# A change to a kernel

A Trainium2 kernel in raw Bass. Each change is traced through the code before it is run; then its result is given, and at the end why.

## The inputs

The reference program's inputs, by name, type and shape:

~~~text
r_dense_features: float32 [512, 128]
ids: int32 [512, 26]
tbl_0: float32 [1000, 128]
tbl_1: float32 [1000, 128]
tbl_2: float32 [12500, 128]
tbl_3: float32 [125000, 128]
tbl_4: float32 [1000, 128]
tbl_5: float32 [1250, 128]
tbl_6: float32 [12500, 128]
tbl_7: float32 [1000, 128]
tbl_8: float32 [12500, 128]
tbl_9: float32 [12500, 128]
tbl_10: float32 [1250, 128]
tbl_11: float32 [12500, 128]
tbl_12: float32 [1000, 128]
tbl_13: float32 [1250, 128]
tbl_14: float32 [1250, 128]
tbl_15: float32 [1000, 128]
tbl_16: float32 [1000, 128]
tbl_17: float32 [12500, 128]
tbl_18: float32 [12500, 128]
tbl_19: float32 [1250, 128]
tbl_20: float32 [1250, 128]
tbl_21: float32 [12500, 128]
tbl_22: float32 [1250, 128]
tbl_23: float32 [1000, 128]
tbl_24: float32 [1000, 128]
tbl_25: float32 [1250, 128]
W_top1: float32 [479, 512]
b_top1: float32 [512]
W_top2: float32 [512, 256]
b_top2: float32 [256]
W_top3: float32 [256, 1]
~~~

## The kernel

This version passes the check below.

~~~python
import concourse.bass as bass
from concourse import mybir
from contextlib import ExitStack
P = 128
D = 128
TILES = 4
NF = 27
SLOTS = (NF - 1) // 2
NPAIR = NF * SLOTS
ZC = 3
ZP = NPAIR // ZC
H1, H2 = 512, 256
N1, N2 = H1 // P, H2 // P
QUADS = 4
QG = P // QUADS
HALVES = 2
GH = QG // HALVES
TR = 125
ROWS = [1000, 1000, 12500, 125000, 1000, 1250, 12500, 1000, 12500, 12500, 1250, 12500, 1000, 1250,
        1250, 1000, 1000, 12500, 12500, 1250, 1250, 12500, 1250, 1000, 1000, 1250]
N_ONEHOT = 10
ONEHOT = sorted(range(len(ROWS)), key=lambda f: ROWS[f])[:N_ONEHOT]
GATHERED = [f for f in range(len(ROWS)) if f not in ONEHOT]
ORDER = [0] + [1 + f for f in ONEHOT + GATHERED]
GRP = 4
GROUPS = [GATHERED[i:i + GRP] for i in range(0, len(GATHERED), GRP)]
KMAX = max(ROWS[f] for f in ONEHOT) // TR
KH = KMAX // 2
WARM = 11
TB = 3
RING = 2
SCHEDULE = """
    onehot onehot group onehot dense onehot group group onehot onehot group onehot group
    onehot onehot group group onehot group group gram group gram group gram group gram gram
    gram group mlp1 mlp2 group mlp1 mlp3 group group mlp2 gram gram mlp3 mlp1 mlp2 mlp3 mlp1
    mlp2 mlp3
"""
OHB = 4
IDK = N_ONEHOT + 1
C_ID = 0
C_NEG = C_ID + P
C_FAR = C_NEG + KMAX
C_LAST = C_FAR + SLOTS
C_END = C_LAST + SLOTS
def partner(k, i):
    if i == k:
        return NF - 1
    return k if k < i <= k + SLOTS else k + SLOTS
def build(nc, dense, ids, ids_rows, tables, consts, pick, w1z, w1d, b1, w2, b2, w3, z_dram, out):
    f32, f32r, i32, f16 = mybir.dt.float32, mybir.dt.float32r, mybir.dt.int32, mybir.dt.float16
    ALU, ACT = mybir.AluOpType, mybir.ActivationFunctionType
    counts = {kind: 0 for kind in ("dense", "onehot", "group", "gram", "mlp1", "mlp2", "mlp3")}
    steps = []
    for kind in SCHEDULE.split():
        n = counts[kind]
        counts[kind] += 1
        of = {"dense": (), "group": divmod(n, len(GROUPS)), "gram": divmod(n, HALVES)}
        steps.append((kind, *of.get(kind, (n,))))
    moves = [s for s in steps if s[0] in ("dense", "onehot", "group")]
    EARLY = len([s for s in steps[:steps.index(("gram", 0, 0))] if s in moves])
    by_dve = [n for n, s in enumerate(moves) if s[0] == "group" and s[2] % 2 == 0]
    with ExitStack() as ctx:
        def sb(name, shape, dt=f32):
            return ctx.enter_context(nc.sbuf_tensor(name, shape, dt))
        def sem(name):
            return ctx.enter_context(nc.semaphore(name))
        ids_sb = sb("ids_sb", [P, TILES, len(ROWS)], i32)
        const_sb = sb("const_sb", [P, C_END])
        dense_sb = sb("dense_sb", [P, TILES, D])
        dense_t = sb("dense_t", [D, TILES, P])
        emb = sb("emb", [P, TILES, len(GATHERED), D])
        cols = sb("cols", [D, TILES, P, NF])
        ids_row = sb("ids_row", [N_ONEHOT, TILES * P], i32)
        ids_near = sb("ids_near", [TR, TB, TILES * P])
        ids_f16 = sb("ids_f16", [IDK, TILES * P], f16)
        pick_sb = sb("pick_sb", [IDK, N_ONEHOT, TR], f16)
        table = sb("table", [TR, TB, KMAX, D])
        table_hi = sb("table_hi", [TR, 2, KMAX, D], f32r)
        table_lo = sb("table_lo", [TR, 2, KMAX, D], f32r)
        onehot = sb("onehot", [TR, OHB, KH, TILES * P], f32r)
        distance = sb("distance", [TR, 2, TILES * P])
        z = sb("z", [P, 2, SLOTS, QG])
        zt = sb("zt", [P, 2, QUADS, ZC, QG])
        w1z_sb = sb("w1z_sb", [P, ZC, H1])
        w1d_sb = sb("w1d_sb", [D, H1])
        w2_sb = sb("w2_sb", [P, N1, H2])
        b2_sb = sb("b2_sb", [P, N2])
        w3_sb = sb("w3_sb", [P, N2])
        h1 = sb("h1", [P, N1, P])
        h2 = sb("h2", [P, N2, P])
        y_sb = sb("y_sb", [P, TILES])
        warm = sb("warm", [P, 512], mybir.dt.bfloat16)
        unread = sb("unread", [1, 1])
        def bank(name):
            return ctx.enter_context(nc.psum_tensor(name, [P, 512], f32))
        ring = [bank(f"ring{i}") for i in range(RING)]
        gram = [bank(f"gram{i}") for i in range(HALVES)]
        h1_ps = [bank(f"h1_ps{i}") for i in range(2)]
        h2_ps = [bank(f"h2_ps{i}") for i in range(N2)]
        id_ps = h2_ps
        ident = const_sb[:, C_ID:C_ID + P]
        s_ids, s_const, s_dense, s_w1, s_w2 = map(sem, ("s_ids", "s_const", "s_dense", "s_w1", "s_w2"))
        s_gather = [[sem(f"s_gather{t}_{g}") for g in range(len(GROUPS))] for t in range(TILES)]
        s_table = [sem(f"s_table{i}") for i in range(TB)]
        s_idrow, s_pick, s_idone, s_id16, s_idb = map(sem, ("s_idrow", "s_pick", "s_idone", "s_id16", "s_idb"))
        s_near_ids = sem("s_near_ids")
        s_hi0 = sem("s_hi0")
        s_hi, s_lo = sem("s_hi"), sem("s_lo")
        s_oh, s_oha = sem("s_oh"), sem("s_oha")
        s_dist = sem("s_dist")
        s_ohused = sem("s_ohused")
        s_full = sem("s_full")
        s_act, s_dve = sem("s_act"), sem("s_dve")
        s_warm = sem("s_warm")
        s_clear = sem("s_clear")
        s_ones = sem("s_ones")
        s_gram = sem("s_gram")
        s_near, s_far, s_z = sem("s_near"), sem("s_far"), sem("s_z")
        s_store = [sem(f"s_store{i}") for i in range(2)]
        s_zt = [sem(f"s_zt{i}") for i in range(2)]
        s_h1m, s_h1 = sem("s_h1m"), sem("s_h1")
        s_h1d = sem("s_h1d")
        s_h2m, s_h2, s_h2d = sem("s_h2m"), sem("s_h2"), sem("s_h2d")
        s_ym, s_y, s_out = sem("s_ym"), sem("s_y"), sem("s_out")
        def bank_of(n):
            if n < EARLY:
                return (ring + h1_ps)[n % (RING + 2)]
            return ring[(n - EARLY) % RING]
        def bank_free(n):
            at = max((m for m in range(n) if bank_of(m) is bank_of(n)), default=None)
            return None if at is None else empties(at)
        def empties(n):
            if n in by_dve:
                return s_dve, by_dve.index(n) + 1
            return s_act, n + 1 - len([m for m in by_dve if m < n])
        def filled(n):
            if moves[n][0] == "onehot":
                return s_ohused, 2 * (moves[n][1] + 1)
            return s_full, len([m for m in moves[:n + 1] if m[0] != "onehot"])
        def high_part(j):
            return (s_hi, j) if j else (s_hi0, 1)
        def ktiles(j):
            return ROWS[ONEHOT[j]] // TR
        def column_out(n):
            s = moves[n]
            if s[0] == "group":
                at = 1 + N_ONEHOT + GRP * s[2]
                return cols[:, s[1], :, at:at + len(GROUPS[s[2]])].rearrange("d p f -> d f p")
            return cols[:, :, :, 0 if s[0] == "dense" else 1 + s[1]]
        def column_in(n):
            s = moves[n]
            if s[0] == "group":
                k = len(GROUPS[s[2]])
                return bank_of(n)[:, 0:k * P].rearrange("d (f p) -> d f p", p=P)
            return bank_of(n)[:, :].rearrange("d (t p) -> d t p", p=P)
        def pair_rows(t):
            rows = z_dram[t].rearrange("(q i) k g -> q (i k) g", q=QUADS)[:, 0:NPAIR]
            return rows.rearrange("q (p c) g -> p q (c g)", c=ZC)
        block = ctx.enter_context(nc.Block())
        @block.sync
        def _(sp):
            def load_table(j):
                k = ktiles(j)
                if j >= TB:
                    sp.wait_ge(s_lo, j - TB + 1)
                rows = tables[ONEHOT[j]].rearrange("(p k) d -> p k d", k=k)
                for a, b in ((0, TR // 16 * 16), (TR // 16 * 16, TR)):
                    sp.dma_start(table[a:b, j % TB, 0:k, :], rows[a:b]).then_inc(s_table[j % TB], 16)
            sp.dma_start(ids_sb[:], ids).then_inc(s_ids, 16)
            sp.dma_start(ids_row[:], ids_rows).then_inc(s_idrow, 16)
            load_table(0)
            load_table(1)
            sp.dma_start(dense_sb[:], dense.rearrange("(p t) d -> p t d", t=TILES)).then_inc(s_dense, 16)
            for j in range(2, N_ONEHOT // 2):
                load_table(j)
            sp.dma_start(w1z_sb[0:ZP, :, :], w1z).then_inc(s_w1, 16)
            sp.dma_start(w1z_sb[ZP:ZP + 1, 0, :], b1).then_inc(s_w1, 16)
            sp.dma_start(w1d_sb[:], w1d).then_inc(s_w1, 16)
            sp.dma_start(w2_sb[:], w2.rearrange("(k p) n -> p k n", p=P)).then_inc(s_w2, 16)
            sp.dma_start(b2_sb[:], b2).then_inc(s_w2, 16)
            sp.dma_start(w3_sb[:], w3).then_inc(s_w2, 16)
            for j in range(N_ONEHOT // 2, N_ONEHOT):
                load_table(j)
            sp.wait_ge(s_ones, 1)
            for t in range(TILES):
                sp.wait_ge(s_z, HALVES * (t + 1))
                sp.dma_start(z_dram[t], z[:, t % 2]).then_inc(s_store[t % 2], 16)
                sp.wait_ge(s_store[t % 2], 16 * (t // 2 + 1))
                if t >= 2:
                    sp.wait_ge(s_h1m, 2 * (t - 1))
                sp.dma_start(zt[0:ZP, t % 2].rearrange("p q c g -> p q (c g)"), pair_rows(t)
                             ).then_inc(s_zt[t % 2], 16)
            sp.wait_ge(s_y, TILES)
            sp.dma_start(out.rearrange("(p t) o -> p (t o)", t=TILES), y_sb[:]).then_inc(s_out, 16)
            sp.wait_ge(s_out, 16)
        @block.gpsimd
        def _(pool):
            pool.wait_ge(s_ids, 16)
            for t in range(TILES):
                for n, f in enumerate(GATHERED):
                    nc.gpsimd.indirect_dma_start(
                        emb[:, t, n, :], None, tables[f],
                        bass.IndirectOffsetOnAxis(ap=ids_sb[:, t, f:f + 1], axis=0),
                    ).then_inc(s_gather[t][n // GRP], 16)
        @block.tensor
        def _(pe):
            n = 0
            def spread_ids(j):
                if j >= 2:
                    pe.wait_ge(s_near_ids, j - 1)
                nc.tensor.matmul(id_ps[j % 2][0:TR, :], pick_sb[:, j, :], ids_f16[:], start=True, stop=True
                                 ).then_inc(s_idb, 1)
            def claim():
                if bank_free(n):
                    pe.wait_ge(*bank_free(n))
            pe.wait_ge(s_warm, 1)
            for _ in range(WARM):
                nc.tensor.matmul(ring[0][:, :], warm[:, 0:P], warm[:, :], start=True, stop=True)
            pe.wait_ge(s_pick, 16)
            pe.wait_ge(s_id16, 1)
            spread_ids(0)
            spread_ids(1)
            pe.wait_ge(s_const, 16)
            for s in steps:
                if s[0] == "dense":
                    claim()
                    pe.wait_ge(s_dense, 16)
                    for t in range(TILES):
                        last = nc.tensor.transpose(bank_of(n)[:, t * P:(t + 1) * P], dense_sb[:, t, :], ident)
                    last.then_inc(s_full, 1)
                    n += 1
                elif s[0] == "onehot":
                    j, k = s[1], ktiles(s[1])
                    claim()
                    for half in range(2):
                        rows = range(half * (k // 2), (half + 1) * (k // 2))
                        pe.wait_ge(s_oh, 2 * j + half + 1)
                        for some in (rows[:-1], rows[-1:]):
                            if some == rows[-1:]:
                                pe.wait_ge(s_oha, j + 1)
                            for part in (table_hi, table_lo):
                                pe.wait_ge(*(high_part(j) if part is table_hi else (s_lo, j + 1)))
                                for row in some:
                                    last = nc.tensor.matmul(
                                        bank_of(n)[:, :], part[:, j % 2, row, :],
                                        onehot[:, (2 * j + half) % OHB, row - rows[0], :],
                                        start=(row == 0 and part is table_hi),
                                        stop=(row == k - 1 and part is table_lo))
                        if half == 0:
                            last.then_inc(s_ohused, 1)
                    last.then_inc(s_ohused, 1)
                    if j + 2 < N_ONEHOT:
                        spread_ids(j + 2)
                    n += 1
                elif s[0] == "group":
                    _, t, g = s
                    claim()
                    pe.wait_ge(s_gather[t][g], 16 * len(GROUPS[g]))
                    for i in range(len(GROUPS[g])):
                        last = nc.tensor.transpose(bank_of(n)[:, i * P:(i + 1) * P],
                                                   emb[:, t, GRP * g + i, :], ident)
                    last.then_inc(s_full, 1)
                    n += 1
                elif s[0] == "gram":
                    _, t, half = s
                    if half == 0:
                        at = max(moves.index(("onehot", N_ONEHOT - 1)),
                                 moves.index(("group", t, len(GROUPS) - 1)))
                        for engine in (True, False):
                            pe.wait_ge(*empties(max(m for m in range(at + 1) if (m in by_dve) == engine)))
                    if t == 0:
                        pe.wait_ge(s_clear, 1)
                    else:
                        pe.wait_ge(s_z, HALVES * (t - 1) + half + 1)
                    for g in range(GH):
                        for q in range(QUADS):
                            x = cols[:, t, QG * q + GH * half + g, :]
                            last = nc.tensor.matmul(
                                gram[half][32 * q:32 * q + NF, NF * g:NF * (g + 1)], x, x,
                                start=True, stop=True, tile_position=(0, 32 * q))
                    last.then_inc(s_gram, 1)
                elif s[0] == "mlp1":
                    t = s[1]
                    if t == 0:
                        pe.wait_ge(s_w1, 48)
                        pe.wait_ge(s_w2, 48)
                    if t:
                        pe.wait_ge(s_h1, t)
                        pe.wait_ge(s_h1d, t)
                    for m in range(N1):
                        o = h1_ps[m // 2][:, (m % 2) * P:(m % 2 + 1) * P]
                        nc.tensor.matmul(o, w1d_sb[:, m * P:(m + 1) * P], dense_t[:, t, :],
                                         start=(m % 2 == 0), stop=False, skip_group_check=True)
                    pe.wait_ge(s_zt[t % 2], 16 * (t // 2 + 1))
                    for m in range(N1):
                        o = h1_ps[m // 2][:, (m % 2) * P:(m % 2 + 1) * P]
                        for c in range(ZC):
                            k = ZP + 1 if c == 0 else ZP
                            last = nc.tensor.matmul(o, w1z_sb[0:k, c, m * P:(m + 1) * P],
                                                    zt[0:k, t % 2, :, c, :], start=False,
                                                    stop=(c == ZC - 1), skip_group_check=True)
                        if m % 2:
                            last.then_inc(s_h1m, 1)
                elif s[0] == "mlp2":
                    t = s[1]
                    if t:
                        pe.wait_ge(s_h2, t)
                        pe.wait_ge(s_h2d, t)
                        pe.wait_ge(s_y, t)
                    for c in range(N1):
                        if c == 0:
                            pe.wait_ge(s_h1, t + 1)
                        if c == N1 // 2:
                            pe.wait_ge(s_h1d, t + 1)
                        for m in range(N2):
                            last = nc.tensor.matmul(h2_ps[m][:, 0:P], w2_sb[:, c, m * P:(m + 1) * P],
                                                    h1[:, c, :], start=(c == 0), stop=(c == N1 - 1))
                            if c == N1 - 1:
                                last.then_inc(s_h2m, 1)
                else:
                    t = s[1]
                    for m in range(N2):
                        pe.wait_ge(*((s_h2, t + 1) if m == 0 else (s_h2d, t + 1)))
                        last = nc.tensor.matmul(h2_ps[0][:, P:P + 1], h2[:, m, :], w3_sb[:, m:m + 1],
                                                start=(m == 0), stop=(m == N2 - 1))
                    last.then_inc(s_ym, 1)
        @block.scalar
        def _(act):
            act.dma_start(pick_sb[:], pick).then_inc(s_pick, 16)
            act.dma_start(const_sb[:], consts).then_inc(s_const, 16)
            act.wait_ge(s_warm, 1)
            nc.scalar.activation(unread[:], warm[0:1, 0:1], ACT.Copy)
            def share(j):
                k = ktiles(j)
                act.wait_ge(s_idb, j + 1)
                if j >= TB:
                    act.wait_ge(s_oh, 2 * (j - TB + 1))
                    act.wait_ge(s_dist, 2 * (j - TB + 1))
                nc.scalar.activation(ids_near[:, j % TB, :], id_ps[j % 2][0:TR, :], ACT.Copy
                                     ).then_inc(s_near_ids, 1)
                act.wait_ge(s_near_ids, j + 1)
                if j:
                    act.wait_ge(s_oha, j)
                for half in range(2):
                    row = (half + 1) * (k // 2) - 1
                    nc.scalar.activation(distance[:, half, :], ids_near[:, j % TB, :], ACT.Abs,
                                         bias=const_sb[0:TR, C_NEG + row:C_NEG + row + 1]).then_inc(s_dist, 1)
                if 2 * j >= OHB:
                    act.wait_ge(s_ohused, 2 * (j + 1) - OHB)
                act.wait_ge(s_dist, 2 * (j + 1))
                h = 2 * j % OHB
                nc.scalar.activation(onehot[:, h:h + 2, k // 2 - 1, :], distance[:], ACT.Relu,
                                     bias=1.0, scale=-1.0).then_inc(s_oha, 1)
            def part_hi(j):
                act.wait_ge(s_table[j % TB], 32 * (j // TB + 1))
                if j >= 2:
                    act.wait_ge(s_ohused, 2 * (j - 1))
                nc.scalar.activation(table_hi[:, j % 2, 0:ktiles(j), :], table[:, j % TB, 0:ktiles(j), :],
                                     ACT.Copy).then_inc(s_hi, 1)
            act.wait_ge(s_const, 16)
            share(0)
            n = 0
            for s in steps:
                if s in moves:
                    if s[0] == "dense":
                        act.wait_ge(*filled(n))
                        nc.scalar.activation(dense_t[:], column_in(n), ACT.Copy)
                    if s[0] == "onehot" and s[1] + 1 < N_ONEHOT:
                        part_hi(s[1] + 1)
                        share(s[1] + 1)
                    if n not in by_dve:
                        act.wait_ge(*filled(n))
                        nc.scalar.activation(column_out(n), column_in(n), ACT.Copy).then_inc(s_act, 1)
                    n += 1
                elif s[0] == "mlp1":
                    t = s[1]
                    act.wait_ge(s_h1m, 2 * t + 1)
                    if t:
                        act.wait_ge(s_h2m, N2 * t)
                    nc.scalar.activation(h1[:, 0:2, :], h1_ps[0][:, 0:2 * P].rearrange("p (m b) -> p m b", b=P),
                                         ACT.Relu).then_inc(s_h1, 1)
                elif s[0] == "mlp2":
                    t = s[1]
                    act.wait_ge(s_h2m, N2 * t + 1)
                    if t:
                        act.wait_ge(s_ym, t)
                    nc.scalar.activation(h2[:, 0, :], h2_ps[0][:, 0:P], ACT.Relu,
                                         bias=b2_sb[:, 0:1]).then_inc(s_h2, 1)
        @block.vector
        def _(dve):
            nc.vector.memset(warm[:], 1.0).then_inc(s_warm, 1)
            for half in range(HALVES):
                last = nc.vector.memset(gram[half][:, :], 0.0)
            last.then_inc(s_clear, 1)
            nc.vector.memset(ids_f16[:], 1.0).then_inc(s_idone, 1)
            dve.wait_ge(s_idone, 1)
            dve.wait_ge(s_idrow, 16)
            nc.vector.tensor_copy(ids_f16[0:N_ONEHOT, :], ids_row[:]).then_inc(s_id16, 1)
            nc.vector.memset(zt[96:P], 1.0).then_inc(s_ones, 1)
            def prepare(j):
                k = ktiles(j)
                dve.wait_ge(s_near_ids, j + 1)
                for half in range(2):
                    h = 2 * j + half
                    if h >= OHB:
                        dve.wait_ge(s_ohused, h - OHB + 1)
                    for c in range(k // 2 - 1):
                        row = half * (k // 2) + c
                        last = nc.vector.tensor_scalar(
                            onehot[:, h % OHB, c, :], ids_near[:, j % TB, :], float(row), None, ALU.is_equal)
                    last.then_inc(s_oh, 1)
                    if half == 0:
                        if j == 0:
                            dve.wait_ge(s_table[0], 32)
                            nc.vector.tensor_copy(table_hi[:, 0, 0:k, :], table[:, 0, 0:k, :]
                                                  ).then_inc(s_hi0, 1)
                        dve.wait_ge(s_table[j % TB], 32 * (j // TB + 1))
                        dve.wait_ge(*high_part(j))
                        if j >= 2:
                            dve.wait_ge(s_ohused, 2 * (j - 1))
                        nc.vector.tensor_tensor(table_lo[:, j % 2, 0:k, :], table[:, j % TB, 0:k, :],
                                                table_hi[:, j % 2, 0:k, :].bitcast(f32),
                                                ALU.subtract).then_inc(s_lo, 1)
            prepare(0)
            n = 0
            for s in steps:
                if s[0] == "onehot" and s[1] + 1 < N_ONEHOT:
                    prepare(s[1] + 1)
                if s in moves:
                    if n in by_dve:
                        dve.wait_ge(*filled(n))
                        nc.vector.tensor_copy(column_out(n), column_in(n)).then_inc(s_dve, 1)
                    n += 1
                elif s[0] == "gram":
                    _, t, half = s
                    if t >= 2:
                        dve.wait_ge(s_store[t % 2], 16 * (t // 2))
                    dve.wait_ge(s_gram, HALVES * t + half + 1)
                    g = gram[half][:, 0:GH * NF].rearrange("p (g j) -> p j g", j=NF)
                    o = z[:, t % 2, :, GH * half:GH * (half + 1)]
                    far, last = (const_sb[:, c:c + SLOTS].bitcast(i32).unsqueeze(2).to_broadcast([P, SLOTS, GH])
                                 for c in (C_FAR, C_LAST))
                    nc.vector.tensor_copy(o, g[:, 0:SLOTS, :]).then_inc(s_near, 1)
                    dve.wait_ge(s_near, HALVES * t + half + 1)
                    nc.vector.copy_predicated(o, far, g[:, SLOTS:2 * SLOTS, :]).then_inc(s_far, 1)
                    dve.wait_ge(s_far, HALVES * t + half + 1)
                    nc.vector.copy_predicated(o, last, g[:, NF - 1:NF, :].to_broadcast([P, SLOTS, GH])
                                              ).then_inc(s_z, 1)
                elif s[0] == "mlp1":
                    t = s[1]
                    dve.wait_ge(s_h1m, 2 * t + 2)
                    if t:
                        dve.wait_ge(s_h2m, N2 * t)
                    nc.vector.tensor_scalar(h1[:, 2:4, :], h1_ps[1][:, 0:2 * P].rearrange("p (m b) -> p m b", b=P),
                                            0.0, None, ALU.max).then_inc(s_h1d, 1)
                elif s[0] == "mlp2":
                    t = s[1]
                    dve.wait_ge(s_h2m, N2 * t + 2)
                    if t:
                        dve.wait_ge(s_ym, t)
                    nc.vector.tensor_scalar(h2[:, 1, :], h2_ps[1][:, 0:P], b2_sb[:, 1:2], 0.0,
                                            ALU.add, ALU.max).then_inc(s_h2d, 1)
                elif s[0] == "mlp3":
                    t = s[1]
                    dve.wait_ge(s_ym, t + 1)
                    nc.vector.tensor_copy(y_sb[:, t:t + 1], h2_ps[0][:, P:P + 1]).then_inc(s_y, 1)
def kernel(**inputs):
    import numpy as np
    import concourse.bacc as bacc
    from concourse.bass_utils import run_bass_kernel_spmd
    nc = bacc.Bacc("TRN2", target_bir_lowering=False, num_devices=1)
    arrays = {}
    def given(name, a):
        arrays[name] = a = np.ascontiguousarray(a)
        return nc.dram_tensor(name, a.shape, mybir.dt.from_np(a.dtype), kind="ExternalInput").ap()
    ids = np.asarray(inputs["ids"]).reshape(P, TILES, len(ROWS))
    w1 = np.asarray(inputs["W_top1"])
    iu, ju = np.triu_indices(NF, k=1)
    row_of = {(int(a), int(b)): r for r, (a, b) in enumerate(zip(iu, ju))}
    pair_rows = []
    consts = np.zeros((P, C_END), np.float32)
    consts[:, C_ID:C_ID + P] = np.eye(P)
    consts[:, C_NEG:C_NEG + KMAX] = -np.arange(KMAX)
    pick = np.zeros((IDK, N_ONEHOT, TR), np.float16)
    for j, f in enumerate(ONEHOT):
        pick[j, j, :] = 1.0
        pick[N_ONEHOT, j, :] = -(ROWS[f] // TR) * np.arange(TR)
    for i in range(NF):
        for k in range(SLOTS):
            j = partner(k, i)
            a, b = sorted((ORDER[i], ORDER[j]))
            pair_rows.append(row_of[a, b])
            at = {k: None, k + SLOTS: C_FAR, NF - 1: C_LAST}[j] if i != k else C_LAST
            if at is not None:
                consts[i::32, at + k] = 1.0
    args = [
        given("dense", inputs["r_dense_features"]),
        given("ids", ids),
        given("ids_rows", ids.transpose(2, 1, 0).reshape(len(ROWS), TILES * P)[ONEHOT]),
        [given(f"tbl_{f}", inputs[f"tbl_{f}"]) for f in range(len(ROWS))],
        given("consts", consts),
        given("pick", pick),
        given("w1z", w1[pair_rows].reshape(ZP, ZC, H1)),
        given("w1d", w1[NPAIR:]),
        given("b1", np.asarray(inputs["b_top1"]).reshape(1, H1)),
        given("w2", inputs["W_top2"]),
        given("b2", np.asarray(inputs["b_top2"]).reshape(N2, P).T),
        given("w3", np.asarray(inputs["W_top3"]).reshape(N2, P).T),
        nc.dram_tensor("z_dram", (TILES, P, SLOTS, QG), mybir.dt.float32, kind="Internal").ap(),
        nc.dram_tensor("y", (TILES * P, 1), mybir.dt.float32, kind="ExternalOutput").ap(),
    ]
    build(nc, *args)
    r = run_bass_kernel_spmd(nc, [arrays], core_ids=[0])
    return r.results[0]["y"]
~~~

## The check

Each version is built for the chip and then run in the instruction-level simulator with its race detector on. The run must end, and the outputs must be finite and agree with the reference within bounds. A version can fail by a data race, a semaphore race, a deadlock, NaN or inf, wrong values, a read of memory that it has not written, or a refusal by the build. The simulator fills memory that was never written with NaN and refuses most reads of bytes that still belong to an earlier tile.

## Change 1, to the kernel above

~~~diff
--- before.py
+++ after.py
@@ -26,13 +26,15 @@
 GROUPS = [GATHERED[i:i + GRP] for i in range(0, len(GATHERED), GRP)]
 KMAX = max(ROWS[f] for f in ONEHOT) // TR
 KH = KMAX // 2
-WARM = 11
+WARM = 5
+WARM_ON = 5
+COLS = TILES * P + 4
 TB = 3
 RING = 2
 SCHEDULE = """
-    onehot onehot group onehot dense onehot group group onehot onehot group onehot group
-    onehot onehot group group onehot group group gram group gram group gram group gram gram
-    gram group mlp1 mlp2 group mlp1 mlp3 group group mlp2 gram gram mlp3 mlp1 mlp2 mlp3 mlp1
+    onehot onehot dense group onehot group onehot group onehot group onehot group onehot group
+    onehot group onehot group onehot group gram gram group gram gram group group
+    gram gram mlp1 group mlp2 group mlp3 mlp1 mlp2 group group gram gram mlp3 mlp1 mlp2 mlp3 mlp1
     mlp2 mlp3
 """
 OHB = 4
@@ -58,7 +60,7 @@
         steps.append((kind, *of.get(kind, (n,))))
     moves = [s for s in steps if s[0] in ("dense", "onehot", "group")]
     EARLY = len([s for s in steps[:steps.index(("gram", 0, 0))] if s in moves])
-    by_dve = [n for n, s in enumerate(moves) if s[0] == "group" and s[2] % 2 == 0]
+    by_dve = [n for n, s in enumerate(moves) if s[0] == "group" and n < EARLY]
     with ExitStack() as ctx:
         def sb(name, shape, dt=f32):
             return ctx.enter_context(nc.sbuf_tensor(name, shape, dt))
@@ -67,9 +69,8 @@
         ids_sb = sb("ids_sb", [P, TILES, len(ROWS)], i32)
         const_sb = sb("const_sb", [P, C_END])
         dense_sb = sb("dense_sb", [P, TILES, D])
-        dense_t = sb("dense_t", [D, TILES, P])
         emb = sb("emb", [P, TILES, len(GATHERED), D])
-        cols = sb("cols", [D, TILES, P, NF])
+        cols = sb("cols", [D, NF, COLS])
         ids_row = sb("ids_row", [N_ONEHOT, TILES * P], i32)
         ids_near = sb("ids_near", [TR, TB, TILES * P])
         ids_f16 = sb("ids_f16", [IDK, TILES * P], f16)
@@ -104,7 +105,8 @@
         s_table = [sem(f"s_table{i}") for i in range(TB)]
         s_idrow, s_pick, s_idone, s_id16, s_idb = map(sem, ("s_idrow", "s_pick", "s_idone", "s_id16", "s_idb"))
         s_near_ids = sem("s_near_ids")
-        s_hi0 = sem("s_hi0")
+        s_first = [sem(f"s_first{i}") for i in range(2)]
+        s_hi0, s_lo0 = sem("s_hi0"), sem("s_lo0")
         s_hi, s_lo = sem("s_hi"), sem("s_lo")
         s_oh, s_oha = sem("s_oh"), sem("s_oha")
         s_dist = sem("s_dist")
@@ -137,50 +139,54 @@
             if moves[n][0] == "onehot":
                 return s_ohused, 2 * (moves[n][1] + 1)
             return s_full, len([m for m in moves[:n + 1] if m[0] != "onehot"])
-        def high_part(j):
-            return (s_hi, j) if j else (s_hi0, 1)
         def ktiles(j):
             return ROWS[ONEHOT[j]] // TR
+        FIRST = [(half * (ktiles(0) // 2), (half + 1) * (ktiles(0) // 2)) for half in range(2)]
+        def high_part(j, half):
+            return (s_hi, j) if j else (s_hi0, half + 1)
+        def low_part(j, half):
+            return (s_lo, j) if j else (s_lo0, half + 1)
+        def loaded(j):
+            return s_table[j % TB], 32 * (j // TB + (1 if j % TB else 0))
         def column_out(n):
             s = moves[n]
             if s[0] == "group":
                 at = 1 + N_ONEHOT + GRP * s[2]
-                return cols[:, s[1], :, at:at + len(GROUPS[s[2]])].rearrange("d p f -> d f p")
-            return cols[:, :, :, 0 if s[0] == "dense" else 1 + s[1]]
+                return cols[:, at:at + len(GROUPS[s[2]]), s[1] * P:(s[1] + 1) * P]
+            return cols[:, 0 if s[0] == "dense" else 1 + s[1], 0:TILES * P]
         def column_in(n):
             s = moves[n]
             if s[0] == "group":
                 k = len(GROUPS[s[2]])
                 return bank_of(n)[:, 0:k * P].rearrange("d (f p) -> d f p", p=P)
-            return bank_of(n)[:, :].rearrange("d (t p) -> d t p", p=P)
+            return bank_of(n)[:, :]
         def pair_rows(t):
             rows = z_dram[t].rearrange("(q i) k g -> q (i k) g", q=QUADS)[:, 0:NPAIR]
             return rows.rearrange("q (p c) g -> p q (c g)", c=ZC)
         block = ctx.enter_context(nc.Block())
         @block.sync
         def _(sp):
-            def load_table(j):
+            def load_table(j, part):
                 k = ktiles(j)
                 if j >= TB:
-                    sp.wait_ge(s_lo, j - TB + 1)
+                    sp.wait_ge(s_lo, j - TB)
                 rows = tables[ONEHOT[j]].rearrange("(p k) d -> p k d", k=k)
                 for a, b in ((0, TR // 16 * 16), (TR // 16 * 16, TR)):
-                    sp.dma_start(table[a:b, j % TB, 0:k, :], rows[a:b]).then_inc(s_table[j % TB], 16)
+                    sp.dma_start(table[a:b, j % TB, part[0]:part[1], :], rows[a:b, part[0]:part[1]]
+                                 ).then_inc(s_table[j % TB] if j else s_first[part[0] > 0], 16)
             sp.dma_start(ids_sb[:], ids).then_inc(s_ids, 16)
-            sp.dma_start(ids_row[:], ids_rows).then_inc(s_idrow, 16)
-            load_table(0)
-            load_table(1)
+            for part in FIRST:
+                load_table(0, part)
+            load_table(1, (0, ktiles(1)))
             sp.dma_start(dense_sb[:], dense.rearrange("(p t) d -> p t d", t=TILES)).then_inc(s_dense, 16)
-            for j in range(2, N_ONEHOT // 2):
-                load_table(j)
+            for j in range(2, N_ONEHOT):
+                load_table(j, (0, ktiles(j)))
             sp.dma_start(w1z_sb[0:ZP, :, :], w1z).then_inc(s_w1, 16)
             sp.dma_start(w1z_sb[ZP:ZP + 1, 0, :], b1).then_inc(s_w1, 16)
             sp.dma_start(w1d_sb[:], w1d).then_inc(s_w1, 16)
             sp.dma_start(w2_sb[:], w2.rearrange("(k p) n -> p k n", p=P)).then_inc(s_w2, 16)
             sp.dma_start(b2_sb[:], b2).then_inc(s_w2, 16)
             sp.dma_start(w3_sb[:], w3).then_inc(s_w2, 16)
-            for j in range(N_ONEHOT // 2, N_ONEHOT):
-                load_table(j)
             sp.wait_ge(s_ones, 1)
             for t in range(TILES):
                 sp.wait_ge(s_z, HALVES * (t + 1))
@@ -220,10 +226,12 @@
             pe.wait_ge(s_id16, 1)
             spread_ids(0)
             spread_ids(1)
-            pe.wait_ge(s_const, 16)
+            for _ in range(WARM_ON):
+                nc.tensor.matmul(ring[0][:, :], warm[:, 0:P], warm[:, :], start=True, stop=True)
             for s in steps:
                 if s[0] == "dense":
                     claim()
+                    pe.wait_ge(s_const, 16)
                     pe.wait_ge(s_dense, 16)
                     for t in range(TILES):
                         last = nc.tensor.transpose(bank_of(n)[:, t * P:(t + 1) * P], dense_sb[:, t, :], ident)
@@ -239,7 +247,7 @@
                             if some == rows[-1:]:
                                 pe.wait_ge(s_oha, j + 1)
                             for part in (table_hi, table_lo):
-                                pe.wait_ge(*(high_part(j) if part is table_hi else (s_lo, j + 1)))
+                                pe.wait_ge(*(high_part if part is table_hi else low_part)(j, half))
                                 for row in some:
                                     last = nc.tensor.matmul(
                                         bank_of(n)[:, :], part[:, j % 2, row, :],
@@ -274,7 +282,7 @@
                         pe.wait_ge(s_z, HALVES * (t - 1) + half + 1)
                     for g in range(GH):
                         for q in range(QUADS):
-                            x = cols[:, t, QG * q + GH * half + g, :]
+                            x = cols[:, :, t * P + QG * q + GH * half + g]
                             last = nc.tensor.matmul(
                                 gram[half][32 * q:32 * q + NF, NF * g:NF * (g + 1)], x, x,
                                 start=True, stop=True, tile_position=(0, 32 * q))
@@ -289,7 +297,7 @@
                         pe.wait_ge(s_h1d, t)
                     for m in range(N1):
                         o = h1_ps[m // 2][:, (m % 2) * P:(m % 2 + 1) * P]
-                        nc.tensor.matmul(o, w1d_sb[:, m * P:(m + 1) * P], dense_t[:, t, :],
+                        nc.tensor.matmul(o, w1d_sb[:, m * P:(m + 1) * P], cols[:, 0, t * P:(t + 1) * P],
                                          start=(m % 2 == 0), stop=False, skip_group_check=True)
                     pe.wait_ge(s_zt[t % 2], 16 * (t // 2 + 1))
                     for m in range(N1):
@@ -326,18 +334,20 @@
                     last.then_inc(s_ym, 1)
         @block.scalar
         def _(act):
+            act.dma_start(ids_row[:], ids_rows).then_inc(s_idrow, 16)
             act.dma_start(pick_sb[:], pick).then_inc(s_pick, 16)
             act.dma_start(const_sb[:], consts).then_inc(s_const, 16)
             act.wait_ge(s_warm, 1)
             nc.scalar.activation(unread[:], warm[0:1, 0:1], ACT.Copy)
-            def share(j):
-                k = ktiles(j)
+            def ids_down(j):
                 act.wait_ge(s_idb, j + 1)
                 if j >= TB:
                     act.wait_ge(s_oh, 2 * (j - TB + 1))
                     act.wait_ge(s_dist, 2 * (j - TB + 1))
                 nc.scalar.activation(ids_near[:, j % TB, :], id_ps[j % 2][0:TR, :], ACT.Copy
                                      ).then_inc(s_near_ids, 1)
+            def share(j):
+                k = ktiles(j)
                 act.wait_ge(s_near_ids, j + 1)
                 if j:
                     act.wait_ge(s_oha, j)
@@ -352,20 +362,25 @@
                 nc.scalar.activation(onehot[:, h:h + 2, k // 2 - 1, :], distance[:], ACT.Relu,
                                      bias=1.0, scale=-1.0).then_inc(s_oha, 1)
             def part_hi(j):
-                act.wait_ge(s_table[j % TB], 32 * (j // TB + 1))
+                act.wait_ge(*loaded(j))
                 if j >= 2:
                     act.wait_ge(s_ohused, 2 * (j - 1))
                 nc.scalar.activation(table_hi[:, j % 2, 0:ktiles(j), :], table[:, j % TB, 0:ktiles(j), :],
                                      ACT.Copy).then_inc(s_hi, 1)
+            def first_hi(half):
+                a, b = FIRST[half]
+                act.wait_ge(s_first[half], 32)
+                nc.scalar.activation(table_hi[:, 0, a:b, :], table[:, 0, a:b, :], ACT.Copy).then_inc(s_hi0, 1)
+            ids_down(0)
+            first_hi(0)
             act.wait_ge(s_const, 16)
             share(0)
+            first_hi(1)
             n = 0
             for s in steps:
                 if s in moves:
-                    if s[0] == "dense":
-                        act.wait_ge(*filled(n))
-                        nc.scalar.activation(dense_t[:], column_in(n), ACT.Copy)
                     if s[0] == "onehot" and s[1] + 1 < N_ONEHOT:
+                        ids_down(s[1] + 1)
                         part_hi(s[1] + 1)
                         share(s[1] + 1)
                     if n not in by_dve:
@@ -389,14 +404,21 @@
         @block.vector
         def _(dve):
             nc.vector.memset(warm[:], 1.0).then_inc(s_warm, 1)
-            for half in range(HALVES):
-                last = nc.vector.memset(gram[half][:, :], 0.0)
-            last.then_inc(s_clear, 1)
             nc.vector.memset(ids_f16[:], 1.0).then_inc(s_idone, 1)
             dve.wait_ge(s_idone, 1)
             dve.wait_ge(s_idrow, 16)
             nc.vector.tensor_copy(ids_f16[0:N_ONEHOT, :], ids_row[:]).then_inc(s_id16, 1)
             nc.vector.memset(zt[96:P], 1.0).then_inc(s_ones, 1)
+            def split(j, a, b, half, done):
+                if j:
+                    dve.wait_ge(*loaded(j))
+                else:
+                    dve.wait_ge(s_first[half], 32)
+                dve.wait_ge(*high_part(j, half))
+                if j >= 2:
+                    dve.wait_ge(s_ohused, 2 * (j - 1))
+                nc.vector.tensor_tensor(table_lo[:, j % 2, a:b, :], table[:, j % TB, a:b, :],
+                                        table_hi[:, j % 2, a:b, :].bitcast(f32), ALU.subtract).then_inc(done, 1)
             def prepare(j):
                 k = ktiles(j)
                 dve.wait_ge(s_near_ids, j + 1)
@@ -409,19 +431,14 @@
                         last = nc.vector.tensor_scalar(
                             onehot[:, h % OHB, c, :], ids_near[:, j % TB, :], float(row), None, ALU.is_equal)
                     last.then_inc(s_oh, 1)
-                    if half == 0:
-                        if j == 0:
-                            dve.wait_ge(s_table[0], 32)
-                            nc.vector.tensor_copy(table_hi[:, 0, 0:k, :], table[:, 0, 0:k, :]
-                                                  ).then_inc(s_hi0, 1)
-                        dve.wait_ge(s_table[j % TB], 32 * (j // TB + 1))
-                        dve.wait_ge(*high_part(j))
-                        if j >= 2:
-                            dve.wait_ge(s_ohused, 2 * (j - 1))
-                        nc.vector.tensor_tensor(table_lo[:, j % 2, 0:k, :], table[:, j % TB, 0:k, :],
-                                                table_hi[:, j % 2, 0:k, :].bitcast(f32),
-                                                ALU.subtract).then_inc(s_lo, 1)
+                    if j == 0:
+                        split(0, *FIRST[half], half, s_lo0)
+                    elif half == 0:
+                        split(j, 0, k, 0, s_lo)
             prepare(0)
+            for half in range(HALVES):
+                last = nc.vector.memset(gram[half][:, :], 0.0)
+            last.then_inc(s_clear, 1)
             n = 0
             for s in steps:
                 if s[0] == "onehot" and s[1] + 1 < N_ONEHOT:
~~~

### Trace

1. The diff, in order.
   - WARM 11 to 5, new WARM_ON, COLS = 516, and a new SCHEDULE.
   - by_dve becomes every group with n < EARLY.
   - dense_t goes; cols becomes [D, NF, 516].
   - New semaphores s_first[2] and s_lo0; s_hi0 is kept.
   - FIRST, high_part, low_part and loaded are new or changed; column_out and column_in take new shapes.
   - sync: load_table takes a part, its wait drops from j - TB + 1 to j - TB, and table 0 signals s_first. The ids_row load leaves, and later tables go ahead of the weights.
   - tensor: five more warm matmuls, the s_const wait moves, the onehot waits change, and gram and mlp1 read the new cols.
   - scalar: ids_row DMA, ids_down split out of share, loaded in part_hi, and first_hi.
   - vector: gram memset moves later, and split replaces the inline low part.

2. Schedule counts. Before the first gram there are 10 onehots, 1 dense and 9 groups, so EARLY = 20. After it come 7 groups, giving 16. There are 8 grams and 4 each of mlp1, mlp2 and mlp3. GATHERED has 16 features, so 4 groups of 4 over 4 tiles fit exactly.

3. Are the h1_ps banks drained before mlp1 of tile 0? Move n=18 (onehot 9) uses 18 % 4 = 2, h1_ps[0]; n=19 (group 2,0) uses h1_ps[1]. gram 0 has at = 18 and waits for scalar through 18. gram 2 precedes mlp1, has at = 22 (group 2,3), and its vector wait is `empties(19)` = (s_dve, 9). Both banks are drained. n=20 takes ring[0], last used by n=16, which empties(16) covers. The bank question closes.

4. Space and layout. cols grows from 27·512·4 = 55296 to 27·516·4 = 55728 bytes, while dense_t frees 2048, so the total falls. The gram operand `cols[:, :, t * P + QG * q + GH * half + g]` has partition dim 0 and 27 elements at step 516; the highest index is 511. The four padding columns are never read. The w1d matmul reads cols[:, 0, ...], written by the dense move at n=2, covered by gram's scalar wait. Legal and written.

5. Warm matmuls. WARM_ON writes ring[0] before move 0, whose first matmul has start=True on the same in-order PE. The Trainium skill says matmuls start and complete in program order. Nothing reads ring[0] in between.

6. Constants on PE: the ident wait now sits in dense, step 3 of the schedule, ahead of every group. scalar waits s_const before share(0), which reads C_NEG. ids_row moves to the scalar queue with s_idrow still awaited by vector.

7. Table 0 in halves. ktiles(0) = 8, FIRST = [(0,4),(4,8)]. Each half has two DMAs (partitions 0:112 and 112:125) adding 32 to its own s_first. first_hi(half) waits 32 and increments s_hi0 to 1 then 2. split(0, half) waits s_first[half] 32 and s_hi0 half+1, then increments s_lo0. PE waits s_hi0 and s_lo0 at half+1. Consistent.

8. loaded(j): j=1 gives s_table[1] 32; j=3 gives s_table[0] 32·(1+0) = 32, right since table 0 no longer counts there; j=4 gives 64; j=9 gives 32·3 = 96 with tables 3, 6, 9 on that semaphore. Counts match.

9. s_lo counts. split(j) for j ≥ 1 increments it, so s_lo = j after table j, up to 9. low_part(j) asks for j. high_part(j) asks s_hi j, with part_hi for j ≥ 1. Consistent.

10. Slot reuse on sync: `if j >= TB: sp.wait_ge(s_lo, j - TB)`. The reader that must be finished is table j - 3. For j=4, s_lo ≥ 1 means split(1) is done, which also waited on part_hi(1). For j=9, s_lo ≥ 6 covers table 6. Both right. For j=3 the wait is s_lo ≥ 0, which is met at once. Table 3 goes into `table[a:b, 0, 0:8, :]`, exactly the bytes of table 0.

11. Does something else order table 3 behind table 0's users? The sync queue before it holds ids_sb, two halves of table 0, table 1, dense and table 2, all DMA starts with no wait between them. Sync never waits on s_first, s_hi0 or s_lo0. The readers are scalar first_hi(0), first_hi(1), and vector split(0, ...). Their waits on s_first order them behind table 0's load only; no wait puts table 3's load behind them. The previous version had s_lo ≥ 1 here, which split 0 raised. Moving that increment to s_lo0 and lowering the wait to s_lo ≥ 0 with it removed the edge.

12. Even the two loads are unordered: the Trainium skill's DMA page says two DMAs on one queue may finish their writes out of order, and only the full completion semaphore orders them. So table 0's load against table 3's is write against write, and table 3's against first_hi and split(0) is write against read. Both exist on every schedule.

13. Possible deadlock in the remainder. ids_down(0) needs s_idb 1 from spread_ids(0), which needs s_pick and s_id16, supplied early. first_hi(1) comes after share(0); vector reaches split(0, half 1) after its compares and waits for s_hi0 2, with no return dependence. ids_down(j+1) needs spread_ids(j+1), issued by PE at onehot j-1. The gram memset is after prepare(0), and s_clear is awaited only by gram 0. sync's later tables wait for s_lo 1 to 6, while weights come behind them, needed first at mlp1. No cycle appears.

14. Weighing. The unordered reuse of table slot 0 is certain, and lies near the beginning. Altered values would be a consequence depending on timing, whereas the race detector should object to the access itself. No build refusal or hang was found in front of it. The forecast is a data race on `table[:, 0]` between table 3's load and the load or reads of table 0.

Verdict before the run: it fails with a data race (chance of passing: 3 in 100).

### Result

The version failed with a data race.

~~~text
RaceCondition: Single-core race (core 0)
WRITE(table) without proper synchronization with prior op READ(table) which is Activation instruction #6, but this WRITE is only synchronized with Activation instructions through #0. The current op is SDMA packets on HWDGE queue of SP (qSPDynamicHW) engines 0,1,2,3,4,5,6,7,8,9,10,11,12,13,14,15 (#10 on engine 0).
Prior Instruction I-1411 : ACT Activation wait:S[s_first0]>=32 out=[dt.float32r@table_hi_set:[[2560, 125], [1, 512]]] in=[dt.float32@table_set:[[3840, 125], [1, 512]], 0, 1, 0] func=ActivationFunctionType.Copy  update:S[s_hi0]++1
Current Instruction I-63 :  SP DMACopy wait:S[s_lo]>=0 out=[dt.float32@table_set:[[3840, 112], [1, 1024]]] in=[dt.float32@tbl_7_set:[[1024, 112], [1, 1024]]] queue=qSPDynamicHW mode=Copy oob_is_err=True cce_op=AluOpType.bypass single_packet=False ant_dge_precooked=True  update:S[s_table0]+=16
~~~

## Trying a fix

Step 11 found this fault: table 3's load, the write from `tbl_7` behind the empty wait `S[s_lo]>=0`, meets `first_hi`'s read, Activation #6, which raises `s_hi0`. The load has to wait until both halves of `split(0, ...)` are done, `s_lo0` at 2.

~~~diff
--- before.py
+++ after.py
@@ -170,5 +170,5 @@
                 k = ktiles(j)
                 if j >= TB:
-                    sp.wait_ge(s_lo, j - TB)
+                    sp.wait_ge(*low_part(j - TB, 1))
                 rows = tables[ONEHOT[j]].rearrange("(p k) d -> p k d", k=k)
                 for a, b in ((0, TR // 16 * 16), (TR // 16 * 16, TR)):
~~~

For table 3 the wait becomes `s_lo0` at 2. Each `split` has waited for its `s_first` and `s_hi0`, so both loads and all four reads of slot 0 precede the write. Tables 4 to 9 keep `s_lo` 1 to 6. Nothing that `prepare(0)` needs is queued behind the new wait, so no cycle appears. A second race, hidden by this early stop, is the remaining risk, in the new schedule or the `cols` layout; it looks small. Chance of passing: 90 in 100.

The patched version passed the check.

The run confirms that table 3's load, which now waits for `s_lo0` at 2, is ordered behind table 0's users, and that no second fault shows in the new schedule or the `cols` layout; the patched version was not run on a chip. The patch cures the fault and gives up only the unsafe overlap of that load with table 0's readers. The split of table 0 into halves stays.

## Why change 1 failed

The deciding rule is in the Trainium skill's architecture overview: the engines run in parallel and synchronize only through semaphores. That queue order does not order two DMAs' writes bears only on the two loads.

Before the change, `s_lo` at 1 stood for table 0's split, which had waited for the load and the high part, so it protected the slot. With no wait in its place, a chip can read table 3's rows as table 0's (not run).

The trace in hindsight. The forecast was right. Step 10 decided it with the wait "which is met at once", and step 11 with the lost edge and the reader that the message names. Step 12 adds the write against write of the two loads. That, and the reads by `split(0, ...)`, which step 11 also lists, follow from the code, but the message names only the ACT read. The pass of the patched version bears out, in the simulator, what steps 3, 8 and 13 found on banks, counts and deadlock.

To carry over. When the first item of a stream gets its own completion semaphore and a slot-reuse wait is lowered by one to match, work out the wait for the first reuse. A threshold of 0 is no wait, and the reuse must wait for the new semaphore's full count, or for another increment that is ordered after it.
